# A change to a kernel

A Trainium2 kernel in raw Bass for eight cores. Each change is traced through the code before it is run; then its result is given, and at the end why.

## The inputs

From the reference program:

~~~python
kernel_name = 'mk_vit_tower_d2_tok_img1024_r4_b74220'
~~~

The reference program's inputs, by name, type and shape, before any split over the cores:

~~~text
x: float32 [16, 3, 96, 96]
L0_tok_W1: float32 [768, 256]
L0_tok_b1: float32 [256]
L0_tok_W2: float32 [256, 256]
L0_tok_b2: float32 [256]
L0_attn_qkv_w: float32 [256, 768]
L0_attn_qkv_b: float32 [768]
L0_attn_out_w: float32 [256, 256]
L0_attn_out_b: float32 [256]
L0_attn_w1: float32 [256, 1024]
L0_attn_b1: float32 [1024]
L0_attn_w2: float32 [1024, 256]
L0_attn_b2: float32 [256]
L0_attn_g1: float32 [256]
L0_attn_be1: float32 [256]
L0_attn_g2: float32 [256]
L0_attn_be2: float32 [256]
L0_ffn_shared_up: float32 [2, 128, 256]
L0_ffn_shared_down: float32 [2, 256, 128]
L0_ffn_routed_up: float32 [16, 128, 256]
L0_ffn_routed_down: float32 [16, 256, 128]
L0_ffn_router_w: float32 [16, 256]
L1_attn_Wq: float32 [256, 256]
L1_attn_bq: float32 [256]
L1_attn_Wk: float32 [256, 256]
L1_attn_bk: float32 [256]
L1_attn_Wv: float32 [256, 256]
L1_attn_bv: float32 [256]
L1_attn_Wo: float32 [256, 256]
L1_attn_bo: float32 [256]
L1_ffn_in_proj_w: float32 [4, 768, 256]
L1_ffn_in_proj_b: float32 [4, 768]
L1_ffn_out_proj_w: float32 [4, 256, 256]
L1_ffn_out_proj_b: float32 [4, 256]
L1_ffn_ln1_w: float32 [4, 256]
L1_ffn_ln1_b: float32 [4, 256]
L1_ffn_lin1_w: float32 [4, 1024, 256]
L1_ffn_lin1_b: float32 [4, 1024]
L1_ffn_lin2_w: float32 [4, 256, 1024]
L1_ffn_lin2_b: float32 [4, 256]
L1_ffn_ln2_w: float32 [4, 256]
L1_ffn_ln2_b: float32 [4, 256]
L1_ffn_gate_w: float32 [4, 256]
L1_ffn_gate_b: float32 [4]
~~~

## The kernel

This version passes the check below. Parts that the changes do not touch are left out, as marked.

~~~python
from contextlib import ExitStack
import numpy as np
import concourse.bass as bass
from concourse import mybir
F32 = mybir.dt.float32
ALU = mybir.AluOpType
ACT = mybir.ActivationFunctionType
AX = mybir.AxisListType
P = 128
CORES = 8
IMAGES = 16
IMG = IMAGES // CORES
TOK = 36
T = IMG * TOK
D = 256
C = D // P
HEADS = 16
HD = D // HEADS
PATCH = 768
# ... lines 20 to 26 stand in the diff
MOE = SHARED + ROUTED
EXPERTS, TOP2 = 4, 2
# ... lines 29 to 34 left out
STACKS = [3, 3, 3, 3, 2, 2]
STACK = max(STACKS)
# ... lines 37 to 48 stand in the diff
    at, out = 0, {}
    for name, n in names:
# ... lines 51 to 57 stand in the diff
    for name, n in ROWS.items():
        out[name] = slice(at, at + n)
# ... lines 60 to 74 left out
    last = f"e{EXPERTS - 1}_qkv"
# ... lines 76 to 80 left out
HALF = HEADS // 2
FIRST = P // 2
REST = T - FIRST
QUERIES = HALF + 1
SUMMED = 5
GROUP = 4
SPAN = 5
HALVES = 2
MIX_COLUMNS = 2 * HALVES * 2 * IMG * SPAN + HALVES * IMG * 2 * TOK
assert REST * HEADS == P
K_IDENT = 0
K_BLOCK = K_IDENT + P
# ... lines 93 to 98 left out
K_SHAPE = K_GROUP + GROUP
# ... lines 100 to 113 left out
def mix_places():
    first = np.zeros((P, 2, HALVES, IMG, 2, SPAN), np.float32)
# ... lines 116 to 119 left out
    rest = np.zeros((P, HALVES, IMG, 2 * TOK), np.float32)
# ... lines 121 to 124 left out
def build_tower(nc, patches, weights, biases, rows, residuals, router, gate, be2, constants, out):
    bcol, nbias = bias_columns()
    rowat, nrows = row_places()
    source, place, weight_columns, held = weight_pieces()
    with ExitStack() as ctx:
        def sb(name, shape):
            return ctx.enter_context(nc.sbuf_tensor(name, shape, F32))
        def sem(name):
            return ctx.enter_context(nc.semaphore(name))
        a_bank = [ctx.enter_context(nc.psum_tensor(f"a_bank{i}", [P, BANK], F32)) for i in range(3)]
        s_bank = ctx.enter_context(nc.psum_tensor("s_bank", [P, 2, BANK], F32))
        a_bank += [s_bank[:, 0], s_bank[:, 1]]
        f_bank = [ctx.enter_context(nc.psum_tensor(f"f_bank{i}", [P, BANK], F32)) for i in range(3)]
        w = sb("w", [P, held])
        kc = sb("kc", [P, K_SHAPE])
        bias = sb("bias", [P, nbias])
        row = sb("row", [P, nrows])
        first_row = sb("first_row", [P, P])
# ... lines 143 to 155 left out
        xt = sb("xt", [P, C, T])
        ut = sb("ut", [T, FF])
        hid = sb("hid", [P, FB, T])
        qk = sb("qk", [T, 2 * D])
        den = sb("den", [PADDED, HEADS])
        scratch = sb("scratch", [P, HEADS ** 3])
        taken = [0]
        def part(partitions, *shape):
# ... lines 164 to 169 left out
        xp = part(P, KP, T)
        qk_e = part(T, 2 * D)
        qk_pos = part(T, 2 * D)
# ... lines 173 to 180 stand in the diff
        top = sb("top", [T, 8])
        lim = sb("lim", [T, 1])
        taken[0] = 0
        heads_prod = part(P, QUERIES, HEADS, HD)
        q_sb = part(P, HALF, HD)
        q_rest = part(P, HD)
        hs = part(P, QUERIES, HEADS)
        hlim = part(P, QUERIES)
        heads_o = part(P, QUERIES, HD)
# ... lines 190 to 195 stand in the diff
        xt3 = part(P, C * IMG, STACK, TOK)
        kx = part(P, C, HB, T)
        v_stack = part(STACK * TOK, IMG, D)
# ... lines 199 to 214 left out
        res_rows = late_part(5, EXPERTS, D)
        out_b, gain1, bias1, bias2, gain2 = (res_rows[:, i] for i in range(5))
# ... lines 217 to 225 left out
        mx = sb("mx", [PADDED, HEADS])
        on = sb("on", [PADDED, D])
        ot = sb("ot", [P, C, T])
# ... lines 229 to 247 stand in the diff
        vx_ready, q_t_full, q_t_ready = sem("vx_ready"), sem("q_t_full"), sem("q_t_ready")
# ... lines 249 to 256 stand in the diff
        rest_ready, heads_full, heads_in, heads_exp, heads_out = (
# ... lines 258 to 260 left out
        attn_taken, residual_dma, bias1_ready, x1_gained = (
            sem(n) for n in ("attn_taken", "residual_dma", "bias1_ready", "x1_gained"))
# ... lines 263 to 280 left out
        def weight(name, k, n, cols):
            at = place[name].start + k * n
            return w[:, at + cols.start:at + cols.stop]
        def bc(name, c):
            at = bcol[name][0] + c
            return bias[:, at:at + 1]
        def ident(r, n):
            return kc[r.start:r.stop, K_IDENT + r.start:K_IDENT + r.start + n]
        def qk_banks(e):
            return (f_bank[1], f_bank[0], f_bank[2]) if e == 1 else (a_bank[0], a_bank[1], a_bank[3])
        def up_banks(e):
# ... lines 292 to 297 stand in the diff
        class Tally:
            def __init__(self, eng):
                self.eng, self.n = eng, {}
            def more(self, s, by=1):
                self.n[s.name] = self.n.get(s.name, 0) + by
                self.eng.wait_ge(s, self.n[s.name])
# ... lines 304 to 306 left out
        on_pe, not_on_pe = slice(0, SUMMED), slice(SUMMED, QUERIES)
# ... lines 308 to 310 left out
        def _(sp):
            def load(name):
                sp.dma_start(w[:, place[name]], weights[:, source[name]]).then_inc(w_dma[name], 16)
# ... lines 314 to 331 stand in the diff
                for i in range(IMG):
                    for s in range(STACK):
                        sp.dma_start(v_copies[TOK * s:TOK * (s + 1), i], v_tok[toks_of[i]]).then_inc(ev_dma, 16)
            sp.wait_ge(acc_ready, EXPERTS)
            sp.dma_start(out, acc[:]).then_inc(out_dma, 16)
            sp.wait_ge(out_dma, 16)
        @block.gpsimd
        def _(pool):
# ... lines 340 to 344 left out
            nc.gpsimd.memset(row[:], 0.0).then_inc(row_zero, 1)
            nc.gpsimd.memset(first_row[:], 0.0).then_inc(first_row_zero, 1)
            pool.wait_ge(first_row_zero, 1)
            nc.gpsimd.memset(first_row[0:1], 1.0).then_inc(first_row_set, 1)
            nc.gpsimd.memset(minus_half[:], -0.5).then_inc(half_set, 1)
# ... lines 350 to 356 stand in the diff
                                          .to_broadcast([T, HC])).then_inc(ones_set, 1)
# ... lines 358 to 361 left out
            cube = [P, HALF - SUMMED, HEADS, HD]
            pool.wait_ge(q_copied, 1)
            pool.wait_ge(first_copied, 1)
            nc.gpsimd.tensor_tensor(heads_prod[:, on_pool], q_sb[:, on_pool].unsqueeze(2).to_broadcast(cube),
                                    k_sb.unsqueeze(1).to_broadcast(cube), ALU.mult).then_inc(pool_products, 1)
            pool.wait_ge(first_copied, 2)
# ... lines 368 to 380 stand in the diff
                nc.gpsimd.tensor_tensor(x1_b, z[:], gain1[:, e], ALU.mult).then_inc(x1_gained, 1)
                pool.wait_ge(x1_gained, e + 1)
                pool.wait_ge(bias1_ready, 1)
                nc.gpsimd.tensor_tensor(x1_b, x1_b, bias1[:, e], ALU.add).then_inc(x1_b_ready, 1)
# ... lines 385 to 391 left out
        def _(pe):
            t = Tally(pe)
            def wait_weight(name):
                pe.wait_ge(w_dma[name], 16)
            def project(o, lhs, name, n, cols, kn=C, start=True, stop=True):
                for k in range(kn):
                    last = nc.tensor.matmul(o, lhs[:, k], weight(name, k, n, cols),
                                            start=start and k == 0, stop=stop and k == kn - 1)
                return last
            def transpose_tokens(o, src, n=C):
                for c in range(n):
                    last = nc.tensor.transpose(o[:, T * c:T * (c + 1)], src[:, P * c:P * (c + 1)], ident(tokens, T))
                return last
            def stay_warm(o, wait):
                for _ in range(WARM[wait]):
                    nc.tensor.matmul(o[:, 0:P], zeros[:], zeros[:], start=True, stop=True)
            def add_bias(o, name, cols=slice(None)):
                return nc.tensor.matmul(o, first_row[:, 0:o.shape[0]], row[:, rowat[name]][:, cols], start=True, stop=False)
# ... lines 410 to 412 left out
            def norm_transposed():
                for c in range(C):
                    t.more([norm_ready, norm_ready_act][c])
                    nc.tensor.transpose([a_bank[1], a_bank[3]][c][:, 0:T], z[:, P * c:P * (c + 1)], ident(tokens, T)
# ... lines 417 to 436 stand in the diff
                last = nc.tensor.matmul(total, xt[:, k], weight("tok_w2", k, D, slice(0, D)), start=False, stop=k == C - 1)
            last.then_inc(sum_full, 1)
            qkv_bank = [a_bank[0][0:T, 0:D], f_bank[1][0:T, 0:D], f_bank[2][0:T, 0:D]]
# ... lines 440 to 445 stand in the diff
            for j, full in ((1, qk_full), (2, v_full), (0, qk_full)):
                project(qkv_bank[j], xt, "l0_qkv", 3 * D, slice(D * j, D * (j + 1)), start=False).then_inc(full, 1)
            pe.wait_ge(residual_ready, 1)
# ... lines 449 to 452 left out
            pe.wait_ge(ones_set, IMG * C)
# ... lines 454 to 460 stand in the diff
            for c in range(C):
                pe.wait_ge(kv_ready, c + 1)
                for i in range(IMG):
                    n = [ROW, TOK][i]
# ... lines 465 to 471 stand in the diff
                                           ident(slice(0, PADDED), PADDED))
            last.then_inc(y_t_full, 1)
# ... lines 474 to 510 stand in the diff
            t.more(norm_t_ready, C)
            pe.wait_ge(gates_dma, 16 * 3)
# ... lines 513 to 546 stand in the diff
                add_bias(q_first[r], "l1_qkv_b", f)
            add_bias(k_first, "l1_qkv_b", slice(D, 2 * D))
            add_bias(v_first, "l1_qkv_b", slice(2 * D, 3 * D))
            k_rest, q_rest_bank, v_rest = s_bank[:, 1, 0:D], f_bank[0][:, 0:D // 4], f_bank[0][:, 0:D]
            quarters = [(slice(P // 4 * n, P // 4 * (n + 1)), slice(D // 4 * n, D // 4 * (n + 1))) for n in range(4)]
            add_bias(k_rest, "l1_qkv_b", slice(D, 2 * D))
            for r, f in quarters:
                nc.tensor.matmul(q_rest_bank[r], first_row[:, r], row[:, rowat["l1_qkv_b"]][:, f], start=True, stop=False)
            norm_transposed()
            wait_weight("l1_qkv")
            t.more(norm_t_ready, C)
            project(k_first, x_first, "l1_qkv", 3 * D, slice(D, 2 * D), start=False).then_inc(heads_full, 1)
            for r, f in halves:
                last = project(q_first[r], x_first[:, :, r], "l1_qkv", 3 * D, f, start=False)
            last.then_inc(heads_full, 1)
            pe.wait_ge(rest_ready, C)
            for k in range(C):
                for r, f in quarters:
                    nc.tensor.matmul(q_rest_bank[r], x_rest[:, k, r], weight("l1_qkv", k, 3 * D, f),
                                     start=False, stop=k == C - 1)
            project(k_rest, x_rest, "l1_qkv", 3 * D, slice(D, 2 * D), start=False).then_inc(heads_full, 1)
            project(v_first, x_first, "l1_qkv", 3 * D, slice(2 * D, 3 * D), start=False).then_inc(heads_full, 1)
            stay_warm(a_bank[3], "scores")
# ... lines 570 to 576 stand in the diff
            sum_products(score_sums)
            pe.wait_ge(rest_step, 1)
            add_bias(v_rest, "l1_qkv_b", slice(2 * D, 3 * D))
            project(v_rest, x_rest, "l1_qkv", 3 * D, slice(2 * D, 3 * D), start=False).then_inc(heads_full, 1)
            pe.wait_ge(residual_ready, 4)
# ... lines 582 to 585 left out
            pe.wait_ge(dve_products, 2)
# ... lines 587 to 593 left out
            def mix(n):
                first = TOK * n // (2 * GROUP)
# ... lines 596 to 633 left out
            def transpose_qk(e):
                pe.wait_ge(eqk_copied, e + 1)
                _, q_t, k_t = qk_banks(e)
                transpose_tokens(k_t, qk[:, D:]).then_inc(eqk_t_full, 1)
                transpose_tokens(q_t, qk).then_inc(eqk_t_full, 1)
            def scores(e):
# ... lines 640 to 680 left out
            def project_out(e):
# ... lines 682 to 685 left out
                for k in range(C):
                    pe.wait_ge(o_t_ready, C * e + k + 1)
                    product = nc.tensor.matmul(o, ot[:, k], weight(f"e{e}_out", k, D, slice(0, D)),
# ... lines 689 to 693 left out
            def up(e, b, first=0, stop=C):
# ... lines 695 to 697 left out
                for k in range(first, stop):
                    pe.wait_ge(x1_ready, C * e + k + 1)
                    product = nc.tensor.matmul(up_banks(e)[0][b][0:T, :], x1[:, k],
# ... lines 701 to 707 left out
            def down(e, first, stop):
                wait_weight(f"e{e}_down")
                o, last = f_bank[1][0:T, 0:D], e == EXPERTS - 1
                for k in range(first, stop):
                    pe.wait_ge([relu_dve, relu_act][k // (FB // 2)], FB // 2 * e + k % (FB // 2) + 1)
                    product = nc.tensor.matmul(o, hid[:, k], weight(f"e{e}_down", k, D, slice(0, D)),
# ... lines 714 to 769 left out
            for e in range(EXPERTS):
# ... lines 771 to 786 left out
                else:
# ... lines 788 to 794 left out
                    down(e, 1, FB)
        @block.scalar
# ... lines 797 to 806 stand in the diff
                return o[:, T * c:T * (c + 1)]
            def scale_chunk():
                t.more(norm_centred)
                act_e.wait_ge(rstd_ready, rstd_of_norm[t.n[norm_centred.name] - 1])
                a.activation(z[:, P:], centred[:, P:], ACT.Identity, scale=rstd[:, 0:1]).then_inc(norm_ready_act, 1)
            def norm_taken(g=None, b=None):
# ... lines 813 to 817 left out
                else:
# ... lines 819 to 827 stand in the diff
                f, bank = slice(D * j, D * (j + 1)), [a_bank[0], f_bank[1]][j][0:T, 0:D]
                act_e.wait_ge(qk_full, n + 1)
                a.activation(qk_e[:, f], bank, ACT.Exp).then_inc(elu_exp, 1)
                a.activation(qk_pos[:, f], bank, ACT.Relu).then_inc(elu_exp, 1)
            act_e.wait_ge(q_t_full, 1)
            a.activation(xt[:].rearrange("p c t -> p (c t)"), a_bank[1][:, 0:C * T], ACT.Copy).then_inc(q_t_ready, 1)
            act_e.wait_ge(y_t_full, 1)
            y_t = a_bank[1][:, 0:C * PADDED].rearrange("p (c r) -> p c r", c=C)
            for i in range(IMG):
# ... lines 837 to 864 stand in the diff
                t.more(norm_t_full)
# ... lines 866 to 872 left out
            act_e.wait_ge(heads_full, 1)
            a.activation(k_sb.rearrange("p a d -> p (a d)"), f_bank[1][:, 0:D], ACT.Copy).then_inc(first_copied, 1)
            act_e.wait_ge(heads_full, 4)
            a.activation(v_sb, f_bank[2][:, 0:D].rearrange("p (a d) -> p d a", d=HD), ACT.Copy).then_inc(first_copied, 1)
# ... lines 877 to 900 left out
            def outputs_t(e):
                act_e.wait_ge(o_t_full, e + 1)
                for c in range(C):
                    o_t = a_bank[3][:, PADDED * c:PADDED * c + ROW * IMG].rearrange("p (i r) -> p i r", r=ROW)[:, :, 0:TOK]
                    a.activation(ot[:, c].rearrange("p (i t) -> p i t", t=TOK), o_t, ACT.Identity,
                                 bias=bc(f"e{e}_bv", c)).then_inc(o_t_ready, 1)
            def affine1(e):
                act_e.wait_ge(z1_t_full, e + 1)
                for c in range(C):
                    a.activation(x1[:, c], features(f_bank[2], c), ACT.Identity, scale=bc(f"e{e}_g1", c),
                                 bias=bc(f"e{e}_be1", c)).then_inc(x1_ready, 1)
# ... lines 912 to 969 left out
        def _(dve):
# ... lines 971 to 973 left out
            def step(ins):
                done[0] += 1
                ins.then_inc(dve_step, 1)
                dve.wait_ge(dve_step, done[0])
            def variance(src, n=0):
                step(v.bn_stats(stats[:], src))
                step(v.bn_aggr(mv[:, n], stats[:]))
                v.tensor_scalar(var_eps[:, n:n + 1], mv[:, n, 1:2], LN_EPS, None, ALU.add).then_inc(var_ready, 1)
# ... lines 982 to 984 left out
            def norm(src):
                v.tensor_scalar(centred[:], src, mv[:, 0, 0:1], None, ALU.subtract).then_inc(norm_centred, 1)
                t.more(norm_centred)
                t.more(rstd_ready)
                v.tensor_scalar(z[:, 0:P], centred[:, 0:P], rstd[:, 0:1], None, ALU.mult).then_inc(norm_ready, 1)
            def norm_taken(g=None, b=None):
# ... lines 991 to 994 left out
                else:
                    v.tensor_copy(xt[:, 1], a_bank[3][:, 0:T]).then_inc(norm_t_ready, 1)
            def select(values, least, first, count, ne, work):
# ... lines 998 to 1003 left out
                step(v.scalar_tensor_tensor(nth, nth, float(count), equal, ALU.is_le, ALU.mult))
                step(v.tensor_tensor(above, above, nth, ALU.add))
# ... lines 1006 to 1013 stand in the diff
            v.tensor_scalar(var_eps[:, 0:1], mv[:, 0, 1:2], 1 + LN_EPS, LN_EPS ** 2, ALU.mult, ALU.add
                            ).then_inc(var_ready, 1)
            v.tensor_scalar(var_eps[:, 1:2], mv[:, 0, 1:2], LN_EPS, None, ALU.add).then_inc(var_ready, 1)
            norm(total)
            v.tensor_copy(h[:], total)
            dve.wait_ge(bias_dma, 16)
            norm_taken("g1", "be1")
            t.more(rstd_ready)
            v.tensor_scalar(xa[:], total, mv[:, 0, 0:1], rstd[:, 1:2], ALU.subtract, ALU.mult).then_inc(residual_ready, 1)
            def elu(j, n):
# ... lines 1024 to 1029 stand in the diff
                v.tensor_scalar(vx[:, :, i, 0:P], f_bank[2][0:T, 0:D].rearrange("p (c f) -> p c f", f=P),
                                kc[tokens, K_IMAGE + i:K_IMAGE + i + 1], None, ALU.mult).then_inc(vx_ready, 1)
# ... lines 1032 to 1053 left out
            v.tensor_copy(h[:], total).then_inc(residual_ready, 1)
            norm_taken()
            dve.wait_ge(router_full, 1)
            v.tensor_reduce(lim[:], a_bank[3][0:T, 0:ROUTED], AX.X, ALU.max, negate=True).then_inc(router_in, 1)
            dve.wait_ge(router_exp, 1)
            step(v.tensor_reduce(lim[:], probs[:], AX.X, ALU.add))
            step(v.reciprocal(lim[:], lim[:]))
            step(v.tensor_scalar(probs[:], probs[:], lim[:, 0:1], None, ALU.mult))
# ... lines 1062 to 1078 stand in the diff
            v.tensor_copy(x_rest[:, 1].rearrange("p (a t) -> p a t", a=HEADS),
                          a_bank[3][:, FIRST:T].unsqueeze(1).to_broadcast([P, HEADS, REST])).then_inc(rest_ready, 1)
            def heads_of(o):
                return o.rearrange("p (a d) -> p a d", d=HD)
# ... lines 1083 to 1086 left out
                                ).then_inc(heads_in, 1)
            def masked(own, values):
# ... lines 1089 to 1101 stand in the diff
                            kc[:, K_ROLE:K_GROUP].unsqueeze(2).to_broadcast(quarter), ALU.mult).then_inc(rest_step, 1)
            dve.wait_ge(rest_step, 1)
# ... lines 1104 to 1113 left out
            dve.wait_ge(heads_full, 5)
            v.tensor_tensor(heads_prod[:, HALF], hs[:, HALF].unsqueeze(1).to_broadcast(square),
# ... lines 1116 to 1125 stand in the diff
            v.tensor_tensor(share, hlim[:, 0:HALF].unsqueeze(2).to_broadcast([P, HALF, GROUP]),
                            group.unsqueeze(1).to_broadcast([P, HALF, GROUP]), ALU.mult)
            step(v.tensor_reduce(heads_o[:, HALF], heads_prod[:, HALF], AX.X, ALU.add))
            v.scalar_tensor_tensor(omask_rest, heads_o[:, HALF].unsqueeze(1).to_broadcast([P, GROUP, HD]), hlim[:, HALF:],
                                   group.unsqueeze(2).to_broadcast([P, GROUP, HD]), ALU.mult, ALU.mult).then_inc(rest_out, 1)
# ... lines 1131 to 1263 left out
def kernel(**inputs):
# ... lines 1265 to 1267 left out
    patches = a["x"].reshape(CORES, IMG, 3, 6, 16, 6, 16).transpose(0, 2, 4, 6, 1, 3, 5).reshape(CORES, KP, P, T)
    patches = patches.transpose(0, 2, 1, 3)
# ... lines 1270 to 1275 left out
    for g, (e, n) in enumerate(UP_GROUPS):
        w[f"moe_up{g}"] = ups[e:e + n].reshape(n * P, D).T
        w[f"moe_down{g}"] = downs[e:e + n].transpose(0, 2, 1).reshape(n * P, D)
    w["l1_qkv"] = np.concatenate([a[f"L1_attn_W{n}"].T for n in "qkv"], axis=1)
# ... lines 1280 to 1286 stand in the diff
        iw, ib = f["in_proj_w"].T, f["in_proj_b"]
# ... lines 1288 to 1291 left out
                    f"e{e}_b1": f["lin1_b"], f"e{e}_g1": f["ln1_w"], f"e{e}_be1": f["ln1_b"]}
# ... lines 1293 to 1299 stand in the diff
        "weights": np.concatenate([chunks(w[n]) for n in source], axis=1),
        "biases": np.concatenate([vectors[n].reshape(k, P).T for n, (_, k) in bcol.items()], axis=1),
# ... lines 1302 to 1317 left out
~~~

## The check

Each version is built for the chip and then run in the instruction-level simulator with its race detector on. The run must end, and the outputs must be finite and agree with the reference within bounds. A version can fail by a data race, a semaphore race, a deadlock, NaN or inf, wrong values, a read of memory that it has not written, or a refusal by the build. The simulator fills memory that was never written with NaN and refuses most reads of bytes that still belong to an earlier tile.

## Change 1, to the kernel above

~~~diff
--- before.py
+++ after.py
@@ -20,7 +20,7 @@
 KP = PATCH // P
 FF = 1024
 FB = FF // P
-W1_PARTS = 3
+W1_PARTS = 2
 KW = KP // W1_PARTS
 BANK = 512
 SHARED, ROUTED, TOPK = 2, 16, 4
@@ -37,12 +37,12 @@
 STACK_AT = [sum(STACKS[:g]) for g in range(len(STACKS))]
 PER_BANK = BANK // P
 UP_GROUPS = [(e, min(PER_BANK, MOE - e)) for e in range(0, MOE, PER_BANK)]
-WARM = {"load": 4, "norm0": 1, "norm1": 4, "norm2": 6, "scores": 1, "heads": 5, "rest": 1, "back": 2,
+WARM = {"load": 7, "half": 2, "norm0": 1, "y": 4, "norm1": 8, "norm2": 6, "scores": 1, "heads": 5, "rest": 1, "back": 2,
         "norm4": 8}
 def softmax_order():
     return [c * HC + b * HB + s for b in range(2) for c in range(C) for s in range(HB)]
 def bias_columns():
-    names = [("tok_b1", C), ("g1", C), ("be1", C), ("g2", C), ("be2", C)]
+    names = [("tok_b1", C), ("g1", C), ("be1", C), ("g2", C), ("be2", C), ("l0_b1", FB)]
     for e in range(EXPERTS):
         names += [(f"e{e}_bq", C), (f"e{e}_bk", C), (f"e{e}_bv", C), (f"e{e}_b1", FB),
                   (f"e{e}_g1", C), (f"e{e}_be1", C)]
@@ -51,7 +51,7 @@
         out[name] = (at, n)
         at += n
     return out, at
-ROWS = {"tok_b2": D, "l0_qkv_b": 3 * D, "l0_out_b": D, "l0_b1": FF, "l0_b2": D, "l1_qkv_b": 3 * D, "l1_out_b": D,
+ROWS = {"tok_b2": D, "l0_qkv_b": 3 * D, "l0_out_b": D, "l0_b2": D, "l1_qkv_b": 3 * D, "l1_out_b": D,
         "gate_b": EXPERTS}
 def row_places():
     at, out = 0, {}
@@ -173,8 +173,7 @@
         vx = part(T, C, IMG, P + HC)
         kv = part(P, C, IMG, P + HC)
         y = part(PADDED, D)
-        act = scratch[0:T, 0:MOE * P].rearrange("p (e f) -> p e f", f=P)
-        act_t = scratch[:, MOE * P:MOE * (P + T)].rearrange("p (e t) -> p e t", t=T)
+        act_t = scratch[:, 0:MOE * T].rearrange("p (e t) -> p e t", t=T)
         probs = sb("probs", [T, ROUTED])
         gates = sb("gates", [T, ROUTED])
         pick = sb("pick", [T, 4, ROUTED])
@@ -190,6 +189,7 @@
         omask = part(P, HALF, GROUP, HD)
         omask_rest = part(P, GROUP, HD)
         share = part(P, HALF, GROUP)
+        pe_prod = heads_prod[:, 0:SUMMED].rearrange("p a b d -> p (a b d)").rearrange("p (s a b) -> p s a b", a=SUMMED, b=HEADS)
         x_first = part(P, C, P)
         x_rest = part(P, C, P)
         taken[0] = 0
@@ -229,19 +229,18 @@
         x1 = sb("x1", [P, C, T])
         acc = sb("acc", [T, D])
         w_dma = {name: sem(f"{name}_dma") for name in source}
-        patch_dma = [sem(f"patch_dma{k}") for k in range(W1_PARTS)]
-        ident_dma, bias_dma, row_dma, gates_dma = (
-            sem(n) for n in ("ident_dma", "bias_dma", "row_dma", "gates_dma"))
+        patch_dma, ident_dma, shape_dma, bias_dma, row_dma, gates_dma = (
+            sem(n) for n in ("patch_dma", "ident_dma", "shape_dma", "bias_dma", "row_dma", "gates_dma"))
         zeros_set, row_zero = sem("zeros_set"), sem("row_zero")
         first_row_zero, first_row_set = sem("first_row_zero"), sem("first_row_set")
         norm_centred, norm_ready, norm_ready_act = sem("norm_centred"), sem("norm_ready"), sem("norm_ready_act")
         norm_t_full, norm_t_ready = sem("norm_t_full"), sem("norm_t_ready")
         sum_full = sem("sum_full")
-        up_full, up_copied, up_t_full, hid_ready = sem("up_full"), sem("up_copied"), sem("up_t_full"), sem("hid_ready")
+        up_full, hid_ready = sem("up_full"), sem("hid_ready")
         var_ready, rstd_ready = sem("var_ready"), sem("rstd_ready")
         residual_ready = sem("residual_ready")
         half_set, dve_step = sem("half_set"), sem("dve_step")
-        tok_full, tok_copied, tok_t_full, tok_ready = (sem(n) for n in ("tok_full", "tok_copied", "tok_t_full", "tok_ready"))
+        tok_full, tok_ready = sem("tok_full"), sem("tok_ready")
         ones_set = sem("ones_set")
         qk_full, v_full = sem("qk_full"), sem("v_full")
         elu_exp, elu_ready = sem("elu_exp"), sem("elu_ready")
@@ -249,8 +248,8 @@
         kv_full, kv_ready, y_full, y_ready = sem("kv_full"), sem("kv_ready"), sem("y_full"), sem("y_ready")
         y_t_full, y_t_ready = sem("y_t_full"), sem("y_t_ready")
         router_full, router_in, router_exp = sem("router_full"), sem("router_in"), sem("router_exp")
-        moe_up_full, moe_gelu, moe_gated = sem("moe_up_full"), sem("moe_gelu"), sem("moe_gated")
-        moe_t_full, moe_t_ready = sem("moe_t_full"), sem("moe_t_ready")
+        moe_up_full, moe_gelu = sem("moe_up_full"), sem("moe_gelu")
+        shared_full, routed_full, routed_summed = sem("shared_full"), sem("routed_full"), sem("routed_summed")
         rest_step = sem("rest_step")
         rest_out, dve_products, pe_sums = sem("rest_out"), sem("dve_products"), sem("pe_sums")
         q_copied, first_copied, pool_products = sem("q_copied"), sem("first_copied"), sem("pool_products")
@@ -292,6 +291,11 @@
             if e + 1 < EXPERTS:
                 return f_bank[0:2], (f_bank[2], f_bank[0])
             return (a_bank[0], a_bank[2]), (f_bank[2], a_bank[1])
+        ffn_bank = [f_bank[1], a_bank[0], f_bank[2], f_bank[0]]
+        def routed_place(r):
+            if r < ROUTED - 2:
+                return [a_bank[0], a_bank[4], a_bank[1], a_bank[3]][r // 2 % 4][0:T, D * (r % 2):D * (r % 2 + 1)]
+            return [a_bank[3], f_bank[0]][r - (ROUTED - 2)][0:T, 0:D]
         rows_of = [slice(ROW * i, ROW * i + TOK) for i in range(IMG)]
         toks_of = [slice(TOK * i, TOK * (i + 1)) for i in range(IMG)]
         tokens = slice(0, T)
@@ -314,18 +318,18 @@
             names = iter(source)
             for k in range(W1_PARTS):
                 load(next(names))
-            sp.dma_start(kc[:], constants).then_inc(ident_dma, 16)
-            load(next(names))
-            sp.dma_start(bias[:], biases).then_inc(bias_dma, 16)
+            sp.dma_start(kc[:, K_IDENT:K_BLOCK], constants[:, K_IDENT:K_BLOCK]).then_inc(ident_dma, 16)
+            for _ in range(2):
+                load(next(names))
+            sp.dma_start(kc[:, K_BLOCK:], constants[:, K_BLOCK:]).then_inc(shape_dma, 16)
             for dst, src in ((rt, router), (gt, gate), (be2_rows, be2)):
                 sp.dma_start(dst[:], src).then_inc(gates_dma, 16)
             for name in names:
                 if name == f"e{EXPERTS - 1}_qkv":
-                    sp.wait_ge(sum_full, 3)
+                    sp.wait_ge(sum_full, 4)
+                    sp.dma_start(res_rows.rearrange("p a b c -> p (a b c)"),
+                                 residuals.rearrange("a b c -> (a b c)").partition_broadcast(T)).then_inc(residual_dma, 16)
                 load(name)
-            sp.wait_ge(sum_full, 4)
-            sp.dma_start(res_rows.rearrange("p a b c -> p (a b c)"),
-                         residuals.rearrange("a b c -> (a b c)").partition_broadcast(T)).then_inc(residual_dma, 16)
             for e in range(1, EXPERTS):
                 sp.wait_ge(ev_copied, e)
                 sp.wait_ge(ev_ready, e)
@@ -350,7 +354,7 @@
             pool.wait_ge(half_set, 1)
             for pad in (qt, on):
                 nc.gpsimd.memset(pad[:], 0.0).then_inc(pads_zero, 1)
-            pool.wait_ge(ident_dma, 16)
+            pool.wait_ge(shape_dma, 16)
             for i in range(IMG):
                 for c in range(C):
                     nc.gpsimd.tensor_copy(vx[:, c, i, P:], kc[tokens, K_IMAGE + i:K_IMAGE + i + 1]
@@ -368,13 +372,13 @@
             pool.wait_ge(heads_exp, 1)
             nc.gpsimd.tensor_tensor(heads_prod[:, on_pool], hs[:, on_pool].unsqueeze(2).to_broadcast(cube),
                                     v_sb.unsqueeze(1).to_broadcast(cube), ALU.mult).then_inc(pool_products, 1)
+            pool.wait_ge(residual_dma, 16)
+            nc.gpsimd.tensor_tensor(bias1, bias1, bias2, ALU.add).then_inc(bias1_ready, 1)
             root()
-            pool.wait_ge(residual_dma, 16)
             pool.wait_ge(norm_ready, 5)
             pool.wait_ge(norm_ready_act, 5)
             for e in range(EXPERTS):
                 nc.gpsimd.tensor_tensor(x_ob[:, e], z[:], out_b[:, e], ALU.add).then_inc(x_ob_ready, 1)
-            nc.gpsimd.tensor_tensor(bias1, bias1, bias2, ALU.add).then_inc(bias1_ready, 1)
             root()
             for e in range(EXPERTS):
                 pool.wait_ge(z1_ready, e + 1)
@@ -417,20 +421,22 @@
                                         ).then_inc(norm_t_full, 1)
             total = a_bank[2][0:T, 0:D]
             pe.wait_ge(zeros_set, 1)
-            stay_warm(a_bank[1], "load")
-            for k in range(KP):
-                if k % KW == 0:
-                    pe.wait_ge(patch_dma[k // KW], 16)
-                    wait_weight(f"tok_w1{k // KW}")
-                last = nc.tensor.matmul(a_bank[0][0:T, 0:D], xp[:, k], w[:, D * k:D * (k + 1)],
-                                        start=k == 0, stop=k == KP - 1)
-            last.then_inc(tok_full, 1)
+            stay_warm(f_bank[0], "load")
+            tok_bank = [a_bank[1], a_bank[0]]
+            pe.wait_ge(patch_dma, 16)
+            for part in range(W1_PARTS):
+                wait_weight(f"tok_w1{part}")
+                for c in range(C):
+                    for k in range(KW * part, KW * (part + 1)):
+                        last = nc.tensor.matmul(tok_bank[c][:, 0:T], w[:, D * k + P * c:D * k + P * (c + 1)], xp[:, k],
+                                                start=k == 0, stop=k == KP - 1)
+                    if part == W1_PARTS - 1:
+                        last.then_inc(tok_full, 1)
+                if part < W1_PARTS - 1:
+                    stay_warm(f_bank[0], "half")
             pe.wait_ge(row_dma, 16)
             pe.wait_ge(first_row_set, 1)
             add_bias(total, "tok_b2")
-            pe.wait_ge(ident_dma, 16)
-            pe.wait_ge(tok_copied, 1)
-            transpose_tokens(a_bank[1], z).then_inc(tok_t_full, 1)
             wait_weight("tok_w2")
             for k in range(C):
                 pe.wait_ge(tok_ready, k + 1)
@@ -440,6 +446,7 @@
             for j in range(3):
                 add_bias(qkv_bank[j], "l0_qkv_b", slice(D * j, D * (j + 1)))
             stay_warm(f_bank[0], "norm0")
+            pe.wait_ge(ident_dma, 16)
             norm_transposed()
             wait_weight("l0_qkv")
             t.more(norm_t_ready, C)
@@ -454,7 +461,6 @@
             for c in range(C):
                 nc.tensor.matmul(s_bank[:, c, 0:IMG * (P + HC)], qk[:, D + P * c:D + P * (c + 1)],
                                  vx[:, c].rearrange("p i f -> p (i f)"), start=True, stop=True).then_inc(kv_full, 1)
-            up_bank = [f_bank[1], a_bank[0]]
             pe.wait_ge(elu_ready, 2)
             transpose_tokens(a_bank[1], qk).then_inc(q_t_full, 1)
             pe.wait_ge(q_t_ready, 1)
@@ -465,7 +471,7 @@
                     last = nc.tensor.matmul(f_bank[0][ROW * i:ROW * i + n, (P + HC) * c:(P + HC) * (c + 1)],
                                             xt[:, c, TOK * i:TOK * i + n], kv[:, c, i], start=True, stop=True)
             last.then_inc(y_full, 1)
-            add_bias(up_bank[0][0:T, :], "l0_b1", slice(0, BANK))
+            stay_warm(f_bank[1], "y")
             pe.wait_ge(y_ready, 1)
             for c in range(C):
                 last = nc.tensor.transpose(a_bank[1][:, PADDED * c:PADDED * (c + 1)], y[:, P * c:P * (c + 1)],
@@ -474,37 +480,34 @@
             wait_weight("l0_out")
             pe.wait_ge(y_t_ready, IMG)
             project(total, xt, "l0_out", D, slice(0, D), start=False).then_inc(sum_full, 1)
-            add_bias(up_bank[1][0:T, :], "l0_b1", slice(BANK, FF))
             stay_warm(f_bank[2], "norm1")
             norm_transposed()
             pe.wait_ge(residual_ready, 2)
             add_bias(total, "l0_b2")
             wait_weight("l0_up")
             t.more(norm_t_ready, C)
-            def ffn_up(b, k):
-                last = nc.tensor.matmul(up_bank[b][0:T, :], xt[:, k], weight("l0_up", k, FF, slice(BANK * b, BANK * (b + 1))),
-                                        start=False, stop=k == C - 1)
-                if k == C - 1:
-                    last.then_inc(up_full, 1)
-            def ffn_transpose(b):
-                pe.wait_ge(up_copied, b + 1)
-                transpose_tokens([f_bank[2], f_bank[0]][b], ut[:, BANK * b:], FB // 2).then_inc(up_t_full, 1)
-            def ffn_down(first, stop):
-                for k in range(first, stop):
-                    pe.wait_ge(hid_ready, k // (FB // 2) + 1)
-                    last = nc.tensor.matmul(total, hid[:, k], weight("l0_down", k, D, slice(0, D)),
-                                            start=False, stop=k == FB - 1)
-                return last
-            for k in range(C):
-                ffn_up(0, k)
-            ffn_up(1, 0)
-            ffn_transpose(0)
-            ffn_up(1, 1)
+            def ffn_up(j):
+                if j >= len(ffn_bank):
+                    pe.wait_ge(hid_ready, j - len(ffn_bank) + 1)
+                for k in range(C):
+                    last = nc.tensor.matmul(ffn_bank[j % len(ffn_bank)][:, 0:T],
+                                            weight("l0_up", k, FF, slice(P * j, P * (j + 1))), xt[:, k],
+                                            start=k == 0, stop=k == C - 1)
+                last.then_inc(up_full, 1)
+            def ffn_down(j):
+                pe.wait_ge(hid_ready, j + 1)
+                return nc.tensor.matmul(total, hid[:, j], weight("l0_down", j, D, slice(0, D)),
+                                        start=False, stop=j == FB - 1)
+            lead = 3
+            for j in range(lead):
+                ffn_up(j)
             add_residual(total, h[:])
             wait_weight("l0_down")
-            ffn_down(0, 2)
-            ffn_transpose(1)
-            ffn_down(2, FB).then_inc(sum_full, 1)
+            for j in range(FB):
+                if j + lead < FB:
+                    ffn_up(j + lead)
+                last = ffn_down(j)
+            last.then_inc(sum_full, 1)
             stay_warm(f_bank[0], "norm2")
             norm_transposed()
             add_residual(total, h[:], start=True)
@@ -513,34 +516,46 @@
             for k in range(C):
                 last = nc.tensor.matmul(a_bank[3][0:T, 0:ROUTED], xt[:, k], rt[:, k], start=k == 0, stop=k == C - 1)
             last.then_inc(router_full, 1)
-            moe_bank = [f_bank[0], f_bank[1], f_bank[2], a_bank[4], a_bank[0]]
-            for g, (_, n) in enumerate(UP_GROUPS):
+            def moe_up(e):
+                g, j = divmod(e, PER_BANK)
+                _, n = UP_GROUPS[g]
                 wait_weight(f"moe_up{g}")
-                project(moe_bank[g][0:T, 0:n * P], xt, f"moe_up{g}", n * P, slice(0, n * P)).then_inc(moe_up_full, 1)
-            moe_t_bank = [a_bank[1], a_bank[3], f_bank[0], f_bank[1], f_bank[2]]
-            def moe_transposed(g):
-                e0, n = UP_GROUPS[g]
-                pe.wait_ge(moe_gated, g + 1)
-                for j in range(n):
-                    last = nc.tensor.transpose(moe_t_bank[g][:, T * j:T * (j + 1)], act[:, e0 + j], ident(tokens, T))
-                last.then_inc(moe_t_full, 1)
-            def moe_down(g):
-                e0, n = UP_GROUPS[g]
+                if e % 2 == 0 and e >= 6:
+                    pe.wait_ge(moe_gelu, e // 2 - 2)
+                for k in range(C):
+                    last = nc.tensor.matmul(f_bank[e // 2 % 3][:, T * (e % 2):T * (e % 2 + 1)],
+                                            weight(f"moe_up{g}", k, n * P, slice(P * j, P * (j + 1))), xt[:, k],
+                                            start=k == 0, stop=k == C - 1)
+                if e % 2:
+                    last.then_inc(moe_up_full, 1)
+            def moe_down(e):
+                g, j = divmod(e, PER_BANK)
+                r = e - SHARED
                 wait_weight(f"moe_down{g}")
-                pe.wait_ge(moe_t_ready, g + 1)
-                for j in range(n):
-                    last = nc.tensor.matmul(total, act_t[:, e0 + j], weight(f"moe_down{g}", j, D, slice(0, D)),
-                                            start=False, stop=e0 + j == MOE - 1)
-                return last
-            for g in range(3):
-                moe_transposed(g)
-            for g in range(len(UP_GROUPS)):
-                if g + 3 < len(UP_GROUPS):
-                    last = moe_down(g)
-                    moe_transposed(g + 3)
-                else:
-                    last = moe_down(g)
-            last.then_inc(sum_full, 1)
+                pe.wait_ge(moe_gelu, e // 2 + 1)
+                if r in (6, ROUTED - 2):
+                    pe.wait_ge(router_exp, 1)
+                if 8 <= r < ROUTED - 2 and r % 2 == 0:
+                    pe.wait_ge(routed_summed, r - 6)
+                if r == ROUTED - 2:
+                    pe.wait_ge(routed_summed, 8)
+                product = nc.tensor.matmul(total if r < 0 else routed_place(r), act_t[:, e],
+                                           weight(f"moe_down{g}", j, D, slice(0, D)),
+                                           start=r >= 0, stop=r >= 0 or e == SHARED - 1)
+                if e == SHARED - 1:
+                    product.then_inc(shared_full, 1)
+                elif r == ROUTED - 1:
+                    product.then_inc(sum_full, 1)
+                elif r >= 0 and (r % 2 or r == ROUTED - 2):
+                    product.then_inc(routed_full, 1)
+            ahead = 6
+            for e in range(ahead):
+                moe_up(e)
+            for e in range(MOE):
+                if e + ahead < MOE:
+                    moe_up(e + ahead)
+                moe_down(e)
+            pe.wait_ge(routed_summed, ROUTED - 4)
             q_first, k_first, v_first = a_bank[0][:, 0:P], f_bank[1][:, 0:D], f_bank[2][:, 0:D]
             halves = [(slice(FIRST * b, FIRST * (b + 1)), slice(P * b, P * (b + 1))) for b in range(2)]
             for r, f in halves:
@@ -570,7 +585,7 @@
             def sum_products(o):
                 for n in range(HD):
                     for r in (slice(0, P // 2), slice(P // 2, P)):
-                        last = nc.tensor.matmul(o[r], ident(r, P // 2), heads_prod[r, on_pe, :, n],
+                        last = nc.tensor.matmul(o[r], ident(r, P // 2), pe_prod[r, n].rearrange("p a b -> p (a b)"),
                                                 start=n == 0, stop=n == HD - 1)
                 last.then_inc(pe_sums, 1)
             pe.wait_ge(dve_products, 1)
@@ -797,10 +812,9 @@
         def _(act_e):
             t = Tally(act_e)
             a = nc.scalar
-            for k in range(W1_PARTS):
-                f = slice(KW * k, KW * (k + 1))
-                act_e.dma_start(xp[:, f], patches[:, f]).then_inc(patch_dma[k], 16)
+            act_e.dma_start(xp[:], patches).then_inc(patch_dma, 16)
             nc.scalar.preload_act_table_set("silu_and_others")
+            act_e.dma_start(bias[:], biases).then_inc(bias_dma, 16)
             act_e.wait_ge(row_zero, 1)
             act_e.dma_start(row[0:1], rows.unsqueeze(0)).then_inc(row_dma, 16)
             def features(o, c):
@@ -819,9 +833,9 @@
                     a.activation(xt[:, 0], features(a_bank[1], 0), ACT.Copy).then_inc(norm_t_ready, 1)
                 t.more(norm_t_full)
             act_e.wait_ge(bias_dma, 16)
-            act_e.wait_ge(tok_t_full, 1)
             for c in range(C):
-                a.activation(xt[:, c], features(a_bank[1], c), ACT.Silu, bias=bc("tok_b1", c)).then_inc(tok_ready, 1)
+                act_e.wait_ge(tok_full, c + 1)
+                a.activation(xt[:, c], [a_bank[1], a_bank[0]][c][:, 0:T], ACT.Silu, bias=bc("tok_b1", c)).then_inc(tok_ready, 1)
             norm_taken("g1", "be1")
             nc.scalar.preload_act_table_set("exp_and_others")
             for n, j in enumerate((1, 0)):
@@ -837,28 +851,17 @@
                 a.activation(xt[:, :, toks_of[i]], y_t[:, :, rows_of[i]], ACT.Copy).then_inc(y_t_ready, 1)
             norm_taken("g2", "be2")
             nc.scalar.preload_act_table_set("gelu_and_others")
-            for b in range(2):
-                act_e.wait_ge(up_full, b + 1)
-                a.activation(ut[:, BANK * b:BANK * (b + 1)], [f_bank[1], a_bank[0]][b][0:T, :], ACT.Copy
-                             ).then_inc(up_copied, 1)
-                act_e.wait_ge(up_t_full, b + 1)
-                f = slice(FB // 2 * b, FB // 2 * (b + 1))
-                a.activation(hid[:, f].rearrange("p f t -> p (f t)"), [f_bank[2], f_bank[0]][b][:, 0:FB // 2 * T], ACT.Gelu
-                             ).then_inc(hid_ready, 1)
+            for j in range(FB):
+                act_e.wait_ge(up_full, j + 1)
+                a.activation(hid[:, j], ffn_bank[j % len(ffn_bank)][:, 0:T], ACT.Gelu, bias=bc("l0_b1", j)).then_inc(hid_ready, 1)
+            nc.scalar.preload_act_table_set("exp_and_others")
             norm_taken()
-            nc.scalar.preload_act_table_set("exp_and_others")
             act_e.wait_ge(router_in, 1)
             a.activation(probs[:], a_bank[3][0:T, 0:ROUTED], ACT.Exp, bias=lim[:, 0:1]).then_inc(router_exp, 1)
-            moe_bank = [f_bank[0], f_bank[1], f_bank[2], a_bank[4], a_bank[0]]
-            for g, (e, n) in enumerate(UP_GROUPS):
+            for g in range(MOE // 2):
                 act_e.wait_ge(moe_up_full, g + 1)
-                a.activation(act[:, e:e + n].rearrange("p e f -> p (e f)"), moe_bank[g][0:T, 0:n * P], ACT.Gelu
+                a.activation(act_t[:, 2 * g:2 * g + 2].rearrange("p e t -> p (e t)"), f_bank[g % 3][:, 0:2 * T], ACT.Gelu
                              ).then_inc(moe_gelu, 1)
-            moe_t_bank = [a_bank[1], a_bank[3], f_bank[0], f_bank[1], f_bank[2]]
-            for g, (e, n) in enumerate(UP_GROUPS):
-                act_e.wait_ge(moe_t_full, g + 1)
-                a.activation(act_t[:, e:e + n].rearrange("p e t -> p (e t)"), moe_t_bank[g][:, 0:n * T], ACT.Copy
-                             ).then_inc(moe_t_ready, 1)
             nc.scalar.preload_act_table_set("exp_and_others")
             scale_chunk()
             for c in range(C):
@@ -1006,8 +1009,6 @@
                 return above
             total = a_bank[2][0:T, 0:D]
             v.memset(zeros[:], 0.0).then_inc(zeros_set, 1)
-            dve.wait_ge(tok_full, 1)
-            v.tensor_copy(z[:], a_bank[0][0:T, 0:D]).then_inc(tok_copied, 1)
             t.more(sum_full)
             step(v.bn_stats(stats[:], total))
             step(v.bn_aggr(mv[:, 0], stats[:]))
@@ -1024,6 +1025,7 @@
                 f = slice(D * j, D * (j + 1))
                 dve.wait_ge(elu_exp, 2 * n)
                 v.scalar_tensor_tensor(qk[:, f], qk_e[:, f], 1.0, qk_pos[:, f], ALU.min, ALU.add).then_inc(elu_ready, 1)
+            dve.wait_ge(shape_dma, 16)
             elu(1, 1)
             dve.wait_ge(v_full, 1)
             for i in range(IMG):
@@ -1062,17 +1064,20 @@
             step(v.max(top[:], probs[:]))
             keep = select(probs[:], top[:, TOPK - 1:TOPK], kc[tokens, K_FIRST:K_FIRST + ROUTED], TOPK, ROUTED, pick)
             step(v.tensor_tensor(gates[:], keep, probs[:], ALU.mult))
-            for g, (e, n) in enumerate(UP_GROUPS):
-                dve.wait_ge(moe_gelu, g + 1)
-                first = max(e, SHARED)
-                r = slice(first - SHARED, e + n - SHARED)
-                v.tensor_tensor(act[:, first:e + n], act[:, first:e + n],
-                                gates[:, r].unsqueeze(2).to_broadcast([T, e + n - first, P]), ALU.mult
-                                ).then_inc(moe_gated, 1)
-            t.more(sum_full)
-            variance(total)
-            norm(total)
-            v.tensor_copy(h[:], total).then_inc(residual_ready, 1)
+            dve.wait_ge(shared_full, 1)
+            step(v.tensor_copy(h[:], total))
+            for r in range(ROUTED):
+                if r < ROUTED - 1:
+                    dve.wait_ge(routed_full, min(r // 2 + 1, ROUTED // 2 - 1) + (r == ROUTED - 2))
+                else:
+                    t.more(sum_full)
+                if r:
+                    dve.wait_ge(routed_summed, r)
+                v.scalar_tensor_tensor(h[:], routed_place(r), gates[:, r:r + 1], h[:], ALU.mult, ALU.add
+                                       ).then_inc(residual_ready if r == ROUTED - 1 else routed_summed, 1)
+            dve.wait_ge(residual_ready, 4)
+            variance(h[:])
+            norm(h[:])
             t.more(norm_t_full, C)
             v.tensor_copy(x_first[:, 1].rearrange("p (b t) -> p b t", b=2),
                           a_bank[3][:, 0:FIRST].unsqueeze(1).to_broadcast([P, 2, FIRST])).then_inc(norm_t_ready, 1)
@@ -1089,13 +1094,14 @@
                 cube = [P, own.stop - own.start, GROUP, HD]
                 v.tensor_tensor(omask[:, own], values.unsqueeze(2).to_broadcast(cube),
                                 share[:, own].unsqueeze(3).to_broadcast(cube), ALU.mult).then_inc(heads_out, 1)
-            cube, square, quarter = [P, SUMMED, HEADS, HD], [P, HEADS, HD], [P, HEADS // 4, HD]
+            cube, square, quarter = [P, HD, SUMMED, HEADS], [P, HEADS, HD], [P, HEADS // 4, HD]
             dve.wait_ge(heads_full, 2)
             v.tensor_copy(q_sb.rearrange("p a d -> p (a d)"), a_bank[0][:, 0:P]).then_inc(q_copied, 1)
             dve.wait_ge(q_copied, 1)
             dve.wait_ge(first_copied, 1)
-            v.tensor_tensor(heads_prod[:, on_pe], q_sb[:, on_pe].unsqueeze(2).to_broadcast(cube),
-                            heads_of(f_bank[1][:, 0:D]).unsqueeze(1).to_broadcast(cube), ALU.mult).then_inc(dve_products, 1)
+            v.tensor_tensor(pe_prod, q_sb[:, on_pe].rearrange("p a d -> p d a").unsqueeze(3).to_broadcast(cube),
+                            heads_of(f_bank[1][:, 0:D]).rearrange("p b d -> p d b").unsqueeze(2).to_broadcast(cube),
+                            ALU.mult).then_inc(dve_products, 1)
             dve.wait_ge(heads_full, 3)
             rest_q = heads_prod[:, HALF, 0:HEADS // 4]
             v.tensor_tensor(rest_q, heads_of(f_bank[0][:, 0:D // 4]),
@@ -1116,10 +1122,9 @@
                             heads_of(f_bank[0][:, 0:D]).rearrange("p b d -> p d b"), ALU.mult)
             dve.wait_ge(first_copied, 2)
             dve.wait_ge(heads_exp, 2)
-            cube = [P, SUMMED, HD, HEADS]
-            v.tensor_tensor(heads_prod[:, on_pe], hs[:, on_pe].unsqueeze(2).to_broadcast(cube),
-                            heads_of(f_bank[2][:, 0:D]).rearrange("p b d -> p d b").unsqueeze(1).to_broadcast(cube),
-                            ALU.mult).then_inc(dve_products, 1)
+            cube = [P, HEADS, SUMMED, HD]
+            v.tensor_tensor(pe_prod, hs[:, on_pe].rearrange("p a b -> p b a").unsqueeze(3).to_broadcast(cube),
+                            heads_of(f_bank[2][:, 0:D]).unsqueeze(2).to_broadcast(cube), ALU.mult).then_inc(dve_products, 1)
             step(v.tensor_reduce(hlim, hs, AX.X, ALU.add))
             step(v.reciprocal(hlim, hlim))
             group = kc[:, K_GROUP:K_SHAPE]
@@ -1280,7 +1285,7 @@
     w["l1_out"] = a["L1_attn_Wo"].T
     w["mix_at"] = mix_places()
     vectors = {"tok_b1": a["L0_tok_b1"], "g1": a["L0_attn_g1"], "be1": a["L0_attn_be1"],
-               "g2": a["L0_attn_g2"], "be2": a["L0_attn_be2"]}
+               "g2": a["L0_attn_g2"], "be2": a["L0_attn_be2"], "l0_b1": a["L0_attn_b1"]}
     for e in range(EXPERTS):
         f = {n: a[f"L1_ffn_{n}"][e] for n in ("in_proj_w", "in_proj_b", "out_proj_w", "out_proj_b", "lin1_w", "lin1_b",
                                               "lin2_w", "lin2_b", "ln1_w", "ln1_b")}
@@ -1293,7 +1298,7 @@
     source, _, _, _ = weight_pieces()
     bcol, _ = bias_columns()
     row = {"tok_b2": a["L0_tok_b2"], "l0_qkv_b": a["L0_attn_qkv_b"], "l0_out_b": a["L0_attn_out_b"],
-           "l0_b1": a["L0_attn_b1"], "l0_b2": a["L0_attn_b2"],
+           "l0_b2": a["L0_attn_b2"],
            "l1_qkv_b": np.concatenate([a["L1_attn_bq"], a["L1_attn_bk"], a["L1_attn_bv"]]),
            "l1_out_b": a["L1_attn_bo"], "gate_b": a["L1_ffn_gate_b"]}
     shared = {
~~~

### Trace

1. Hunks in order.
 - W1_PARTS 3→2 (KW 3). WARM gains entries. `l0_b1` moves from row to bias columns.
 - `act` goes; `act_t` becomes scratch[:, 0:1296]. `pe_prod` is a new view of heads_prod.
 - Semaphores: one patch_dma, new shape_dma, and shared_full/routed_full/routed_summed replace moe_gated/moe_t_*.
 - `ffn_bank` and `routed_place` are new.
 - SP: kc is split, and residual and e3 loads follow sum_full 4. Pool: shape_dma, and the bias1 add moves earlier.
 - PE: token layer written feature-major into a_bank[1]/a_bank[0]; FFN over 4 banks; MoE up over f_bank, down into total and routed places; sum_products reads pe_prod.
 - ACT: direct Silu and Gelu. DVE: gated sums into h; pe_prod writes.
 - Host: l0_b1 moves.

2. Token layer. Do two open groups share a bank? c=0 goes to a_bank[1], c=1 to a_bank[0]; each has `start=k == 0` at k=0 and `stop` at k=5, and "half" warm-up writes f_bank[0]. A `first_mm` clears only its own bank, as the Trainium skill's PSUM page says, so neither partial sum is lost. Each c increments tok_full once in the last part. ACT waits c+1 and writes xt[:, c]; PE waits `tok_ready, k + 1`. a_bank[0] is next written by qkv add_bias, after tok_ready 2. `w[:, D * k + P * c:...]` is [128,128] and xp[:, k] is [128,72], giving [128,72]. The removed tok_copied and tok_t_full have lost their waits too.

3. kc split. Identity columns come under ident_dma, which PE awaits before the first norm_transposed. Pool reads K_IMAGE after shape_dma 16; DVE waits for it before `elu(1, 1)`, ahead of its first K_IMAGE read. PE's later kc reads of the shape columns, if any, lie in omitted lines.

4. FFN. Banks are f1, a0, f2, f0. j=0..3 have no bank wait; j=4 waits hid_ready 1 (f1 read), j=7 waits 4 (f0 read). In the down loop, j=0 issues ffn_up(3) and then ffn_down(0) with hid_ready 1; j=4 issues ffn_up(7); j=7 waits 8. ACT needs only up_full j+1, so no cycle exists. The earlier f0 contents (y) are covered by `y_ready`, and f1's warm-up follows elu_ready 2. All ACT reads are done once hid_ready 8 passes.

5. SP. Can `sum_full, 4` block something needed earlier? Loads listed after e3_qkv are in omitted lines, though the last expert's pieces are not needed before MoE ends. residual_dma had the same sum_full 4 gate already. Pool's bias1 add awaits it after the heads products, which themselves follow sum_full 4.

6. MoE up. f_bank[e//2%3], columns 72·(e%2). e=0,1 use f0, e=2,3 f1, e=4,5 f2; e=6 waits moe_gelu 1, e=8 waits 2, e=16 waits 6 (group 5, f2). The odd group's start clears bits of a finished even group, whose data stays. ACT reads 144 columns after moe_up_full g+1 and writes act_t[2g:2g+2]. No wait forms a loop: seven ups run before the first down, and ACT's router_exp needs only router_full and DVE.

7. MoE down. e=0,1 accumulate into total; shared_full rises at e=1, and DVE copies total to h. The PE read of h by add_residual precedes that on PE, whose matmuls complete in program order. Routed places: r=0,1 a0; 2,3 a4; 4,5 a1; 6,7 a3; 8,9 a0; 10,11 a4; 12,13 a1; 14 a3; 15 f0. Waits: r=6 router_exp (a3 scores read by both engines); r=8 summed 2; r=10 summed 4; r=12 summed 6; r=14 summed 8. Each frees exactly the earlier pair. routed_full: r=1,3,...,13 give 7, r=14 gives 8; DVE waits 1 at r=0, 4 at r=6, 7 at r=12, 8 at r=14. r=15 raises sum_full to 4, which DVE awaits. f0 was last read by ACT as group 6, and e=17 waits moe_gelu 9, so writing r=15 there is ordered.

8. DVE chain. Each sum waits routed_summed r, so h's in-place updates are ordered; r=15 increments residual_ready in place of routed_summed. Thus routed_summed ends at 15, and the read of r=15 is certified by residual_ready, not by routed_summed.

9. What does PE write after the last down? `pe.wait_ge(routed_summed, ROUTED - 4)` is a wait for 12: r=0..11 have been read.
 - q_first is a_bank[0], last read as r=8,9: summed 10, covered.
 - k_first is f_bank[1], ACT group 7; v_first is f_bank[2], group 8: covered by moe_gelu 9.
 - k_rest is s_bank[:, 1] = a4, r=10,11: summed 12, covered.
 - q_rest_bank is `f_bank[0][:, 0:D // 4]`. The lines
 `for r, f in quarters: nc.tensor.matmul(q_rest_bank[r], first_row[:, r], ..., start=True, stop=False)`
 write f_bank[0] columns 0:64 on all 128 partitions. Nothing between the wait for 12 and these matmuls waits for anything; add_bias is one matmul.

10. Does any other edge protect f_bank[0]? Its r=15 product, f_bank[0][0:72, 0:256], is read by
 `v.scalar_tensor_tensor(h[:], routed_place(r), gates[:, r:r + 1], h[:], ...)`
 at r=15, after sum_full 4 and routed_summed 15. PE's first later wait that covers this read is inside norm_transposed (`t.more(norm_ready)`), which comes after the quarter matmuls. When PE passes 12, DVE may still owe r=12,13,14,15. PE needs only a few bias matmuls before it overwrites columns 0:64. So the DVE read and the PE write of the same bytes have no order. The PSUM page also names a TensorE write with a VectorE read of one bank × quadrant as a collision, so even disjoint columns would not help. If PE wins, h for those columns gets the query bias times a gate: a wrong value as a consequence.

11. Could the old code's order still hold here? The old f_bank[0] use ended with an ACT read that PE awaited through moe_t_ready; those waits are gone. r=14 in a_bank[3] is safe, since a_bank[3] is next written by norm_transposed after norm_ready.

12. Heads. pe_prod is 1280 columns viewed as [128,16,5,16]; the first write is indexed (d,a,b), the second (b,a,d), and `pe_prod[r, n]` flattens to 80, giving the same sums as before. One PSUM operand per op, f_bank[1] after first_copied 1 and f_bank[2] after first_copied 2, so ACT's reads are finished. These lines raise no finding.

13. Weighing. The token layer, FFN, up banks and routed reuse are ordered. The exposed spot is f_bank[0]: routed product 15 is still unread when the q_rest bias matmuls write it, because the wait stops at 12. This missing edge exists on every schedule and precedes any comparison of outputs. A data race in PSUM is expected, with wrong values as its possible consequence.

Verdict before the run: it fails with a data race (chance of passing: 4 in 100).

### Result

The version failed with a data race.

~~~text
PsumBankConflict: PSUM bank conflict (core 0): DVE READ(f_bank0) and the earlier PE WRITE(f_bank0) both use PSUM bank 5, partitions 0-31, and nothing orders them: the earlier instruction is PE instruction #161 and engine DVE is only synchronized with PE instructions through #155.
Prior Instruction I-486 :  PE Matmult out=[dt.float32@f_bank0_set:[[512, 32], [1, 64]]] in=[dt.float32@row_set+1536:[[2564, 128], [1, 64]], dt.float32@first_row_set:[[128, 128], [1, 32]]] start_tensor_calc=True stop_tensor_calc=False tile_size=(128, 32) tile_position=(0, 0) 
Current Instruction I-1405 : DVE TensorScalarPtr wait:S[routed_summed]>=15 out=[dt.float32@h_set:[[256, 72], [1, 256]]] in=[dt.float32@f_bank0_set:[[512, 72], [1, 256]], dt.float32@gates_set+15:[[16, 72], [1, 1]], dt.float32@h_set:[[256, 72], [1, 256]]] op0=AluOpType.mult reverse0=False op1=AluOpType.add reverse1=False apply_transpose=False is_tensor_scalar_addr=False is_scalar_tensor_tensor=True is_tensor_tensor_scan=False negate_second_output=False  update:S[residual_ready]++1
~~~

## Trying a fix

Trace steps 9 and 10 found this. PE Matmult I-486 (#161) writes columns 0:64 of f_bank0, partitions 0-31; DVE's I-1405 reads routed product 15 there, synchronized only through PE #155. PE needs a wait for that read's `residual_ready` increment, the fourth, before the quarter matmuls.

~~~diff
--- before.py
+++ after.py
@@ -566,4 +566,5 @@
             quarters = [(slice(P // 4 * n, P // 4 * (n + 1)), slice(D // 4 * n, D // 4 * (n + 1))) for n in range(4)]
             add_bias(k_rest, "l1_qkv_b", slice(D, 2 * D))
+            pe.wait_ge(residual_ready, 4)
             for r, f in quarters:
                 nc.tensor.matmul(q_rest_bank[r], first_row[:, r], row[:, rowat["l1_qkv_b"]][:, f], start=True, stop=False)
~~~

The fourth increment is attached to the DVE read of f_bank0, so all four quarter matmuls, I-486 included, follow that read. No cycle appears: DVE needs sum_full 4 and routed_full, both raised by PE before the new wait. DVE itself waits for residual_ready 4 after the loop, so the count fits. What remains is a second fault hidden behind this one, likely in the re-viewed head products or in the split constants, whose readers partly stand in left-out lines. Chance of passing: 82 in 100.

The patched version passed the check.

The pass confirms that the added wait for `residual_ready` 4 cures the fault; the patched version was not run on a chip. It gives up only the overlap of the quarter matmuls with DVE's last sums. Issuing them after `norm_transposed()` would also do, since `norm_ready` follows the same read. The printed lines show three increments of `residual_ready`; that the one on this read is the fourth rests on an increment in left-out lines, and DVE's own wait for 4 right after the loop agrees with it. The forecast says "What remains is a second fault hidden behind this one"; the run reported none. No hunk was tested alone.

## Why change 1 failed

The message and the Trainium skill's PSUM page give the rule: accesses by two engines to one bank × quadrant must be ordered. Before the change, f_bank[0]'s last reader ahead of the quarter matmuls was ACT's copy of MoE group 2, which PE awaited through `moe_t_ready`. A chip can raise `PSUM_COLLISION` or read wrong product columns; this was not run there.

The trace in hindsight. The verdict was right. Steps 9 and 10 decided it, and they hold. Step 5 rests partly on left-out load names, and step 3 leaves PE's later constant reads to left-out lines. The pass of the patched version, which keeps the token, FFN, MoE and heads changes, supports in the simulator that they raised no fault; it settles nothing about the chip. Step 10's wrong h values are possible but were not observed, since the detector stopped first.

To carry over. When a PSUM bank gets a new last reader, find the next write or read by another engine in the same bank × quadrant and check that some wait orders it after that read, by the read's own increment or by one that follows it; here a count of 12 left the read of product 15 uncovered.
